# A change to a kernel

A Trainium2 kernel in raw Bass. Each change is traced through the code before it is run; then its result is given, and at the end why.

## The inputs

From the reference program:

~~~python
kernel_name = 'mk_macaron_d2_jaxref_r8_a08d59'
~~~

The reference program's inputs, by name, type and shape:

~~~text
L0_attn_x: float32 [8, 256, 256]
L0_attn_W_in: float32 [1024, 256]
L0_attn_conv_w: float32 [512, 4]
L0_attn_conv_b: float32 [512]
L0_attn_Wx: float32 [160, 512]
L0_attn_dt_ln_w: float32 [128]
L0_attn_b_ln_w: float32 [16]
L0_attn_c_ln_w: float32 [16]
L0_attn_Wdt: float32 [512, 128]
L0_attn_dt_bias: float32 [512]
L0_attn_A: float32 [512, 16]
L0_attn_D: float32 [512]
L0_attn_Wout: float32 [256, 512]
L0_ffn_gate_w: float32 [16, 256]
L0_ffn_w13: float32 [16, 352, 256]
L0_ffn_w2: float32 [16, 256, 176]
L0_ffn_sw13: float32 [704, 256]
L0_ffn_sw2: float32 [256, 352]
L1_attn_Wq: float32 [256, 256]
L1_attn_bq: float32 [256]
L1_attn_Wk: float32 [256, 256]
L1_attn_bk: float32 [256]
L1_attn_Wv: float32 [256, 256]
L1_attn_bv: float32 [256]
L1_attn_Wo: float32 [256, 256]
L1_attn_bo: float32 [256]
L1_ffn_SU_ug: float32 [256]
L1_ffn_SU_dp: float32 [1024]
L1_ffn_Wscale_ug: float32 [2048]
L1_ffn_Wscale_dp: float32 [256]
L1_ffn_W_up: float32 [1024, 256]
L1_ffn_W_gate: float32 [1024, 256]
L1_ffn_W_down: float32 [256, 1024]
~~~

## The kernel

This version passes the check below. Parts that the changes do not touch are left out, as marked.

~~~python
from contextlib import ExitStack
import numpy as np
import concourse.bass as bass
from concourse import mybir
F32 = mybir.dt.float32
F32R = mybir.dt.float32r
ALU = mybir.AluOpType
ACT = mybir.ActivationFunctionType
AX_X = mybir.AxisListType.X
P = 128
BATCH, SEQ, HID = 8, 256, 256
TOK = BATCH * SEQ
TILES = TOK // P
CHUNK = 512
NCH = TOK // CHUNK
KB = HID // P
EPS = 1e-5
NEXP, TOPK, EINT = 16, 6, 176
FEAT = NEXP * EINT + 2 * EINT
MOE_TILES = -(-FEAT // P)
MOE_G = 5
ONES_ROW = NEXP
INTER = 1024
FFN_TILES = INTER // P
# ... lines 25 to 27 left out
HEADS, HD = 16, 16
HSLOT = 32
HGRP = P // HSLOT
NGRP = HEADS // HGRP
MASKED = -1e30
class Sem:
    def __init__(self, k, name, per=0, credit=0, passes=0, total=0):
        self.per, key = per, k.kind + name
        if key in k.used:
            self.sem, self.base = k.used[key]
        else:
            self.sem, self.base = k.ctx.enter_context(k.nc.semaphore(key)), credit
            if credit:
                k.credits.append(self)
        k.used[key] = self.sem, self.base + (total or passes * per)
    def wait(self, eng, count, it=0):
        v = it * self.per + (count + self.base)
        if isinstance(v, int) and v <= 0:
            return
        eng.wait_ge(self.sem, v)
    def __rmatmul__(self, ins):
        ins.then_inc(self.sem, 1)
        return ins
class Kern:
    def __init__(self, nc, ctx):
        self.nc, self.ctx, self.kind, self.credits, self.used = nc, ctx, "", [], {}
        self.base = 20480
        self.psum = ctx.enter_context(nc.psum_tensor("psum", [P, 8, 512], F32))
        self.X = self.keep("X", [P, TILES, HID])
        self.xH = self.keep("xnT_hi", [P, KB, TOK], F32R)
        self.xL = self.keep("xnT_lo", [P, KB, TOK], F32R)
        self.acc_at = self.base
        self.accT = self.keep("accT", [P, KB, TOK])
        self.gate = self.keep("gate_table", [64, TOK], F32R)
        self.ident = self.keep("ident", [P, P])
        self.xst = self.keep("x_stage", [P, 2, 2, HID])
        self.st6 = self.keep("bn6", [P, 2, 2, 6])
        self.mv = self.keep("mean_var", [P, 2, 2, 2])
        self.rs = self.keep("rstd", [P, 2, 2])
        self.half = self.keep("minus_half", [P, 16])
        self.gw = self.keep("gate_w_raw", [P, KB, NEXP])
        self.gwp = self.keep("gate_w_parts", [P, KB, 2 * NEXP], F32R)
        self.lgT = self.keep("logitsT_parts", [2 * NEXP, CHUNK])
        self.fold = self.keep("add_parts", [2 * NEXP, NEXP])
        self.lg = self.keep("logits", [P, TILES, NEXP])
        self.ex = self.keep("exps", [P, TILES, NEXP])
        self.mx = self.keep("top8", [P, TILES, 8])
        self.rest = self.keep("not_chosen", [P, TILES, NEXP])
        self.red = self.keep("row_stats", [P, TILES])
        self.red2 = self.keep("row_stats2", [P, TILES])
        self.s_const = Sem(self, "const")
        self.s_init = Sem(self, "init")
        self.s_half = Sem(self, "half")
        self.s_own = Sem(self, "own")
        self.arena = self.base
    def own(self, e):
        e.sem_inc(self.s_own.sem, 1)
    def at(self, name, shape, dt, off):
# ... lines 86 to 90 left out
class Arena:
    def __init__(self, k, tag):
        self.k, self.tag, self.off = k, tag, k.arena
    def new(self, name, shape, dt=F32, over=None):
        off = self.off if over is None else over
        t = self.k.at(self.tag + name, shape, dt, off)
        end = off + -(-4 * int(np.prod(shape[1:])) // 32) * 32
        if over is None:
            self.off = end
        return t
def three(e, out, wH, wL, xH, xL, start, stop):
    e.matmul(out, wH, xH, start=start, stop=False)
    e.matmul(out, wH, xL, start=False, stop=False)
    return e.matmul(out, wL, xH, start=False, stop=stop)
class Tail:
    def __init__(self, k, tag, entry=False, last=False, route=False):
        self.k, self.entry, self.last, self.route = k, entry, last, route
        k.kind = "tail_"
        self.src_ready = None
        self.src = None
        if not entry:
            self.s_back = Sem(k, "back", 2, passes=NCH)
            self.s_add = Sem(k, "add", 2, credit=1, passes=NCH)
        if last:
            self.s_store = Sem(k, "store")
            return
        self.s_st = Sem(k, "bnst", 4, passes=NCH)
        self.s_ag = Sem(k, "bnag", 4, passes=NCH)
        self.s_ve = Sem(k, "vareps", 2, passes=NCH)
        self.s_rs = Sem(k, "rstd", 2, passes=NCH)
        self.s_xs = Sem(k, "xs", 2, passes=NCH)
        self.s_fw = Sem(k, "fw", 2, passes=NCH)
        self.s_xH = Sem(k, "xH", 2, credit=1, passes=NCH)
        self.s_xL = Sem(k, "xL", 2, credit=1, passes=NCH)
        if entry:
            self.s_in = [Sem(k, f"in{c}") for c in range(NCH)]
        if route:
            self.n = NCH if entry else 1
            self.r_lgT = Sem(k, "r_lgT", 1, passes=NCH)
            self.r_lgTs = Sem(k, "r_lgTs", 1, passes=NCH)
            self.r_lg = Sem(k, "r_lg", 1, passes=NCH)
            self.r_v = Sem(k, "r_v", 8 + 8 * self.n, passes=NCH // self.n)
            self.r_ex = Sem(k, "r_ex", 1, passes=NCH // self.n)
# ... lines 134 to 139 stand in the diff
        self.s_xH.wait(e, 2, c)
        self.s_xL.wait(e, 2, c)
        if self.route:
            self.r_cH.wait(e, 1, c)
            self.r_cL.wait(e, 1, c)
    def idle(self, e, c):
# ... lines 146 to 149 left out
        if self.route:
            self.r_cH.wait(e, 0, c)
            self.r_cL.wait(e, 0, c)
    def pe(self, e, c, slot):
        k, p = self.k, slot // 2
        if slot in (0, 2) and not self.entry:
            if slot == 0:
# ... lines 157 to 167 left out
        if slot in (1, 3) and not self.last:
# ... lines 169 to 184 left out
        if slot in (1, 3) and not self.last:
# ... lines 186 to 228 left out
    def choose(self, e, c, bank):
# ... lines 230 to 232 left out
        def step(ins, wait=True):
# ... lines 234 to 237 left out
        over = red.unsqueeze(2).broadcast_to([P, t, NEXP])
# ... lines 239 to 266 left out
    def sync(self, e):
        for c in range(NCH):
            self.s_add.wait(e, 2, c)
            e.dma_start(self.out[c * CHUNK:(c + 1) * CHUNK, :].rearrange("(n p) f -> p n f", p=P),
                        self.k.X[:, 4 * c:4 * c + 4, :]).then_inc(self.s_store.sem, 16)
        e.wait_ge(self.s_store.sem, 16 * NCH)
    def pool(self, e, c, slot):
        if slot in (0, 2) and not self.last:
# ... lines 275 to 280 left out
    def add(self, e, c, p):
        rows = self.k.X[:, bass.ds(c * 4 + 2 * p, 2), :]
# ... lines 283 to 310 left out
    def low(self, e, c, p):
# ... lines 312 to 316 left out
        e.tensor_tensor(k.xL[:, :, cols], self.bank(p).rearrange("p (k t) -> p k t", k=KB),
                        k.xH[:, :, cols].bitcast(F32), ALU.subtract) @ self.s_xL
    def dve(self, e, c, slot):
        p = slot // 2
        if slot in (0, 2):
# ... lines 322 to 324 left out
        if slot in (1, 3):
            self.low(e, c, p)
        if slot == 5:
            self.choose(e, c, self.bank())
        if slot == 6:
# ... lines 330 to 337 stand in the diff
        S = NCH * G
        self.S = S
        self.s_raw = [Sem(k, f"raw{i}", 32 if rows is not None else 16, passes=groups) for i in range(G)]
        self.s_wH = Sem(k, "wH", G, passes=groups)
        self.s_wL = Sem(k, "wL", G, passes=groups)
        self.s_gu = Sem(k, "gu", S, passes=groups)
        self.s_cb = Sem(k, "cb", S, passes=groups)
        self.s_dn = Sem(k, "dn", S, credit=G, passes=groups)
        self.s_silu = Sem(k, "silu", S, passes=groups)
        self.s_hH = Sem(k, "hH", S, passes=groups)
        self.s_t = Sem(k, "t", S, credit=2, passes=groups)
        self.s_h = Sem(k, "h", S, passes=groups) if rows is not None else None
        self.s_hL = Sem(k, "hL", S, credit=2, passes=groups)
        self.s_acc = Sem(k, "acc", 4, credit=1, passes=groups)
        self.s_zero = Sem(k, "zero", total=1)
# ... lines 353 to 367 stand in the diff
        if not last:
            with e.Fori(0, self.NG - 1) as g:
                for s in range(1, self.S):
                    step(g, s, False)
                step(g + 1, 0, False)
        for s in range(1, self.S):
            step(self.NG - 1, s, True)
    def tails(self, fn, e, s, late=0):
# ... lines 376 to 396 stand in the diff
                for t in range(self.G):
                    self.s_wH.wait(e, t + 1, g)
                    self.s_wL.wait(e, t + 1, g)
                    nxt = g * self.G + (self.G + t)
                    e.dma_start(self.raw[:, t, :], self.pack[bass.ds(nxt, 1), :, :].rearrange("o p n -> (o p) n")).then_inc(self.s_raw[t].sem, 16)
                    if self.rows is not None:
                        e.dma_start(self.raws[:, t, :], self.rows[bass.ds(nxt, 1), :, :].rearrange("o p n -> (o p) n")).then_inc(self.s_raw[t].sem, 16)
        if self.tail.last:
            self.tail.sync(e)
# ... lines 406 to 412 stand in the diff
            for slot in (0, 2):
                self.tail.pool(e, c, slot)
# ... lines 415 to 420 stand in the diff
        self.s_t.wait(e, s - 1, g)
        cols = slice(c * CHUNK, (c + 1) * CHUNK)
        for half in range(2):
            for kb in range(KB):
                w = slice((half * KB + kb) * P, (half * KB + kb + 1) * P)
                m = three(e, k.psum[:, b + half, :], self.wH[:, t, w], self.wL[:, t, w],
                          k.xH[:, kb, cols], k.xL[:, kb, cols], kb == 0, kb == KB - 1)
        m @ self.s_gu
    def cb(self, e, g, s):
        if self.rows is None:
            return
        c, t = divmod(s, self.G)
        e.matmul(self.k.psum[:, 4, :], self.rw[:, t, :], self.k.gate[:, c * CHUNK:(c + 1) * CHUNK],
                 start=True, stop=True) @ self.s_cb
    def down(self, e, g, s):
        c, t = divmod(s, self.G)
# ... lines 437 to 440 left out
        for ob in range(KB):
            w = slice(2 * KB * P + ob * P, 2 * KB * P + (ob + 1) * P)
            m = three(e, self.k.psum[:, 5 + ob, :], self.wH[:, t, w], self.wL[:, t, w],
# ... lines 444 to 454 stand in the diff
            elif not last:
                self.gu(e, g + 1, 0)
            self.down(e, g, s)
            if s + 1 < self.S:
                self.cb(e, g, s + 1)
            elif not last:
                self.cb(e, g + 1, 0)
            if last:
# ... lines 463 to 468 stand in the diff
        e.activation(self.wH[:, t, :], self.raw[:, t, :], ACT.Copy) @ self.s_wH
    def split_lo(self, e, g, t):
        if self.rows is not None:
            self.s_raw[t].wait(e, self.s_raw[t].per, g)
            self.s_dn.wait(e, t + 1 - self.G, g)
            e.tensor_copy(self.rw[:, t, :], self.raws[:, t, :])
        self.s_wH.wait(e, t + 1, g)
        e.tensor_tensor(self.wL[:, t, :], self.raw[:, t, :], self.wH[:, t, :].bitcast(F32),
                        ALU.subtract) @ self.s_wL
    def splits(self, fn, e, g, s, last):
        if s < self.G - 1:
            fn(e, g, s + 1)
        elif s == self.S - 1 and not last:
# ... lines 482 to 488 stand in the diff
            self.s_gu.wait(e, s + 1, g)
            self.s_hL.wait(e, s - 1, g)
            e.activation(self.hb[:, b, :], self.k.psum[:, 2 * b, :], ACT.Silu) @ self.s_silu
            (self.s_h or self.s_t).wait(e, s + 1, g)
            self.s_dn.wait(e, s - 1, g)
            e.activation(self.hH[:, b, :], self.hb[:, b, :], ACT.Copy) @ self.s_hH
# ... lines 495 to 505 stand in the diff
            cols = slice(c * CHUNK, (c + 1) * CHUNK)
            e.scalar_tensor_tensor(k.accT[:, :, cols], k.psum[:, 5:5 + KB, :], 0.5,
                                   k.accT[:, :, cols], ALU.mult, ALU.add) @ self.s_acc
        def step(g, s, last):
            b, (c, t) = s % 2, divmod(s, self.G)
            tail = self.tail if last and c and t < 5 else None
            self.splits(self.split_lo, e, g, s, last)
# ... lines 513 to 529 left out
            self.s_dn.wait(e, s - 1, g)
            e.tensor_tensor(self.hL[:, b, :], self.hb[:, b, :], self.hH[:, b, :].bitcast(F32),
                            ALU.subtract) @ self.s_hL
            if tail and t in (1, 3):
                tail.stats(e, c - 1, t // 2)
            if tail and t in (2, 4):
                tail.low(e, c - 1, t // 2 - 1)
# ... lines 537 to 543 stand in the diff
    def wait(self, eng, count, c):
        self.sem.wait(eng, self.shift + c + count)
class Entry:
# ... lines 547 to 549 left out
    def __init__(self, k, x, tail, prep):
        self.k, self.x, self.tail, self.prep = k, x, tail, prep
    def sync(self, e):
        for c in range(NCH):
            e.dma_start(self.k.X[:, 4 * c:4 * c + 4, :],
                        self.x[c * CHUNK:(c + 1) * CHUNK, :].rearrange("(n p) f -> p n f", p=P)
                        ).then_inc(self.tail.s_in[c].sem, 16)
    def tensor(self, e):
        t, ps = self.tail, self.k.psum
        def route(c):
# ... lines 560 to 602 left out
class Scan:
    def __init__(self, k, tag, ins, before, tail):
        self.k, self.ins, self.before, self.tail = k, ins, before, tail
# ... lines 606 to 648 left out
        self.s_o = Sem(k, "o", 1)
        self.s_fin = Sem(k, "fin", 1)
        self.s_v = Sem(k, "v", 14)
        self.s_load = Sem(k, "load")
        self.s_wh, self.s_wl = Sem(k, "wh"), Sem(k, "wl")
        self.s_one = Sem(k, "one")
        tail.src_ready, tail.src = self.s_fin, lambda c: self.fin
        a = Arena(k, tag)
        new = a.new
        self.wcols = [KB * 2 * IN, IB * XP, IN, IB * HID]
        total = sum(self.wcols)
        self.wH, self.wL = new("w_hi", [P, total], F32R), new("w_lo", [P, total], F32R)
        self.u = new("u", [P, IB, CHUNK])
        self.sg = new("silu_gate", [P, IB, CHUNK])
        at = a.off
# ... lines 664 to 666 left out
        at = a.off
        self.dA = new("decay", [P, 2, IB, CHUNK])
        small = Arena(k, tag)
        small.off = at
# ... lines 671 to 675 left out
        assert small.off <= a.off
        at = a.off
        self.st = [new(f"state{i}", [P, IB, CHUNK]) for i in range(self.NBUF)]
        self.raw = new("w_raw", [P, total], over=at)
        self.Bs = new("B_all", [P, 2, CHUNK])
        self.bc = new("BC", [64, CHUNK], F32R)
        self.fin = new("out", [P, KB, CHUNK], over=at + 3 * 4 * IB * CHUNK)
        self.cw, self.cb = new("conv_w", [P, IB, KCONV]), new("conv_b", [P, IB])
        self.lnw = [new("dt_ln", [P, 1]), new("bc_ln", [2 * NST, 1])]
        self.mean = [new("mean_ts", [P, P]), new("mean_bc", [2 * NST, 2 * NST])]
        self.eps = new("eps", [P, 1])
        self.dtb, self.A, self.D = new("dt_bias", [P, IB]), new("A", [P, IB, NST]), new("D", [P, IB])
# ... lines 688 to 693 stand in the diff
    NBUF = 4
    NORM = (RANK, 2 * NST)
    def weight(self, n, cols):
# ... lines 697 to 703 stand in the diff
        pre(0, lambda a, b: None)
        with e.Fori(0, NCH - 1) as c:
# ... lines 706 to 714 stand in the diff
            e.dma_start(self.raw[:, at:at + n], i[w]).then_inc(self.s_load.sem, 16)
            at += n
        for dst, name in ((self.cw, "conv_w"), (self.cb, "conv_b"), (self.lnw[0], "dt_ln"),
# ... lines 718 to 723 stand in the diff
        k = self.k
        self.before.ready(e, NCH - 1)
        e.memset(self.mean[0][:], 1.0 / RANK) @ self.s_one
        e.memset(self.eps[:], EPS) @ self.s_one
        def pre(c, tail):
# ... lines 729 to 736 left out
            e.memset(self.dA[:].rearrange("p a b (s t) -> p (a b s) t", t=SEQ)[:, :, 0], 0.0) @ self.s_dz
# ... lines 738 to 743 left out
        def main(c, more):
# ... lines 745 to 750 left out
                                self.Bs[:, n % 2, :].unsqueeze(1).broadcast_to([P, IB, CHUNK]),
                                ALU.mult) @ self.s_m1
# ... lines 753 to 761 stand in the diff
                w = self.weight(0, slice(kb * 2 * IN + m * P, kb * 2 * IN + (m + 1) * P))
                x = three(e, ps[:, bank, :], *w, k.xH[:, kb, cols], k.xL[:, kb, cols], kb == 0, kb == KB - 1)
            x @ self.s_in
        def x_proj(c, ib, rows=(0, 1)):
            self.s_ul.wait(e, ib + 1, c)
            for i in rows:
                a, n = ((0, RANK), (RANK, 2 * NST))[i]
                w = self.weight(1, slice(ib * XP + a, ib * XP + a + n))
# ... lines 770 to 777 left out
        def pre(c, tail):
# ... lines 779 to 814 left out
        def main(c, more):
# ... lines 816 to 836 left out
            for ib in range(IB):
                self.s_yl.wait(e, ib + 1, c)
                for ob in range(KB):
                    w = self.weight(3, slice(ib * HID + ob * P, ib * HID + (ob + 1) * P))
                    x = three(e, ps[:, 4 + ob, :], *w, self.uH[:, ib, :], self.uL[:, ib, :],
                              ib == 0, ib == IB - 1)
                if ib == IB - 1:
# ... lines 844 to 857 stand in the diff
            e.activation(self.u[:, m, :], self.u[:, m, :], ACT.Silu) @ self.s_u
            self.s_u.wait(e, m + 1, c)
            e.activation(self.uH[:, m, :], self.u[:, m, :], ACT.Copy) @ self.s_uh
# ... lines 861 to 863 left out
        def conv_in(c, m):
# ... lines 865 to 867 left out
            e.activation(self.hpad[:, m, :, KCONV - 1:], ps[:, m, :].rearrange("p (s t) -> p s t", s=2),
                         ACT.Copy) @ self.s_hp
            e.activation(self.u[:, m, :], ps[:, m, :], ACT.Identity, bias=self.cb[:, m:m + 1],
                         scale=self.cw[:, m, KCONV - 1:KCONV]) @ self.s_cv
        def pre(c, tail):
# ... lines 873 to 919 left out
        def main(c, more):
# ... lines 921 to 934 left out
            for m in range(IB):
                self.s_yg.wait(e, m + 1, c)
                e.activation(self.uH[:, m, :], self.u[:, m, :], ACT.Copy) @ self.s_yh
                if more and m:
                    conv_in(c + 1, m - 1)
            self.s_o.wait(e, 1, c)
            e.activation(self.fin[:], ps[:, 4:6, :], ACT.Copy) @ self.s_fin
            if more:
# ... lines 943 to 957 stand in the diff
                            ALU.subtract) @ sem
        def conv(c, m):
# ... lines 960 to 962 left out
            for tap in range(KCONV - 1):
                last = tap == KCONV - 2
                e.scalar_tensor_tensor(um, self.hpad[:, m, :, tap:tap + SEQ], self.cw[:, m, tap:tap + 1],
# ... lines 966 to 968 left out
        def pre(c, tail):
# ... lines 970 to 1011 left out
        def main(c, more):
# ... lines 1013 to 1017 left out
            for n in range(NST):
                st, cb = self.st[n % self.NBUF], ps[:, 5 + 2 * (n % 2), :]
# ... lines 1020 to 1026 left out
                if n < NST - 1:
                    e.tensor_tensor(st[:], st[:], cb.unsqueeze(1).broadcast_to([P, IB, CHUNK]),
                                    ALU.mult) @ self.s_z
                else:
                    for m in range(IB):
                        e.tensor_tensor(st[:, m, :], st[:, m, :], cb, ALU.mult) @ self.s_zb
            for m in range(IB):
# ... lines 1034 to 1036 left out
                self.s_v.wait(e, 10 + m + 1, c)
                e.tensor_tensor(self.u[:, m, :], self.u[:, m, :], self.sg[:, m, :], ALU.mult) @ self.s_yg
# ... lines 1039 to 1045 stand in the diff
        self.k, self.ins, self.before, self.tail = k, ins, before, tail
        k.kind = tag
        U = self.UNITS
        self.s_in = Sem(k, "in", 8)
        self.s_q = Sem(k, "q", 4)
        self.s_k = Sem(k, "k", 4)
        self.s_vT = Sem(k, "vT", 2)
        self.s_vTs = Sem(k, "vTs", 2)
        self.s_vt = Sem(k, "vt", 1)
        self.s_v = Sem(k, "v", 2)
        self.s_S = Sem(k, "S", U)
        self.s_max = Sem(k, "max", U)
        self.s_nm = Sem(k, "nm", U)
        self.s_exp = Sem(k, "exp", U)
        self.s_T = Sem(k, "T", U)
        self.s_pt = Sem(k, "pt", U)
        self.s_pv = Sem(k, "pv", U)
        self.s_rec = Sem(k, "rec", U)
        self.s_pn = Sem(k, "pn", U)
        self.s_oH = Sem(k, "oH", 4)
        self.s_oL = Sem(k, "oL", 4)
        self.s_o = Sem(k, "o", 1)
        self.s_fin = Sem(k, "fin", 1)
# ... lines 1069 to 1096 stand in the diff
            at += n
# ... lines 1098 to 1103 stand in the diff
        self.before.ready(e, NCH - 1)
        e.memset(self.v[:], 0.0) @ self.s_vz
        self.run(e, lambda c, tail: tail(0, 4), lambda c, more: None, self.tail.pool)
    @staticmethod
    def unit(u):
        b, i = divmod(u, 8)
        r, gg = i % HGRP, i // HGRP
# ... lines 1111 to 1117 stand in the diff
            s = 2 * (u % 2)
            if u >= 2:
                self.s_exp.wait(e, u - 1, c)
            for j in range(2):
                n = (j + 1) * P
                for x, (h, g) in enumerate(heads):
                    e.matmul(ps[:, s + j, x * n:(x + 1) * n],
                             self.q[r:r + HSLOT, g, b * SEQ + j * P:b * SEQ + (j + 1) * P],
                             self.kk[r:r + HSLOT, g, b * SEQ:b * SEQ + n], start=True, stop=False)
                    m = e.matmul(ps[:, s + j, (x + 1) * n - P:(x + 1) * n], self.one[:], self.mask[:],
# ... lines 1128 to 1151 left out
        def project(c, which, block, bank, sem):
# ... lines 1153 to 1157 left out
            x @ sem
# ... lines 1159 to 1165 left out
        def pre(c, tail):
# ... lines 1167 to 1184 left out
        def main(c, more):
# ... lines 1186 to 1201 left out
            for ob in range(KB):
                for g in range(NGRP):
                    w = self.weight(3, slice(g * HID + ob * P, g * HID + (ob + 1) * P))
                    x = three(e, ps[:, 4 + ob, :], *w, self.oH[:, g, :], self.oL[:, g, :],
                              g == 0, g == NGRP - 1)
# ... lines 1207 to 1220 stand in the diff
            s = 2 * (u % 2)
            self.s_nm.wait(e, u + 1, c)
            if u >= 3:
                self.s_T.wait(e, u - 2, c)
            for x in range(2):
                e.activation(self.p0[:, u % 3, x, :], ps[:, s, x * P:(x + 1) * P], ACT.Exp,
                             bias=self.nm[:, u % 3, x:x + 1], accum_out=self.sums[:, u % 3, x:x + 1])
                m = e.activation(self.p1[:, u % 3, x, :], ps[:, s + 1, x * SEQ:(x + 1) * SEQ], ACT.Exp,
# ... lines 1229 to 1231 left out
        def out_hi(c, n):
            b, gg = divmod(n, 2)
            self.s_pv.wait(e, 4 * n + 4, c)
            e.activation(self.oH[:, 2 * gg:2 * gg + 2, b * SEQ:(b + 1) * SEQ],
                         ps[:, 6 + gg, :].rearrange("p (x t) -> p x t", x=2), ACT.Copy) @ self.s_oH
# ... lines 1237 to 1241 left out
        def pre(c, tail):
            tail(0, 2)
            for ob in range(KB):
                self.s_vT.wait(e, ob + 1, c)
                e.activation(self.vT[:, ob, :], ps[:, 3 + ob, :], ACT.Identity, bias=self.bv[:, ob:ob + 1]) @ self.s_vTs
# ... lines 1247 to 1249 left out
            for j in range(2):
                e.activation(self.v[:, 2 * j:2 * j + 2, :, 0:HD],
                             ps[:, 5 + j, :].rearrange("p (a h d) -> p a h d", a=2, d=HD), ACT.Copy) @ self.s_v
        def main(c, more):
# ... lines 1254 to 1260 left out
            self.s_o.wait(e, 1, c)
            for ob in range(KB):
                m = e.activation(self.fin[:, ob, :], ps[:, 4 + ob, :], ACT.Identity, bias=self.bo[:, ob:ob + 1])
            m @ self.s_fin
# ... lines 1265 to 1280 stand in the diff
            if u >= 3:
                self.s_exp.wait(e, u - 2, c)
# ... lines 1283 to 1287 left out
        def divide(c, u):
# ... lines 1289 to 1291 left out
            for x in range(2):
                for p, at in ((self.p0, x), (self.p1, 2 + x)):
                    m = e.tensor_scalar(p[:, u % 3, x, :], p[:, u % 3, x, :],
                                        self.rec[:, u % 3, at:at + 1], None, ALU.mult)
# ... lines 1296 to 1303 left out
        def out_lo(c, n):
            b, gg = divmod(n, 2)
            self.s_oH.wait(e, n + 1, c)
            at = (slice(None), slice(2 * gg, 2 * gg + 2), slice(b * SEQ, (b + 1) * SEQ))
            e.tensor_tensor(self.oL[at], ps[:, 6 + gg, :].rearrange("p (x t) -> p x t", x=2),
                            self.oH[at].bitcast(F32), ALU.subtract) @ self.s_oL
        def pre(c, tail):
            tail(0, 1)
            for g in range(NGRP):
                self.s_in.wait(e, NGRP + g + 1, c)
                bank = (6, 0, 1, 2)[g]
                e.scalar_tensor_tensor(self.kk[:, g, :].rearrange("p (s t) -> p s t", s=2),
                                       ps[:, bank, :].rearrange("p (s t) -> p s t", s=2),
                                       self.bk[:, g:g + 1],
                                       self.pat[:, g, :].unsqueeze(1).broadcast_to([P, 2, SEQ]),
# ... lines 1319 to 1322 left out
        def main(c, more):
# ... lines 1324 to 1326 left out
            for u in range(self.UNITS):
# ... lines 1328 to 1330 left out
                    divide(c, u + 1)
                take(c, u)
# ... lines 1333 to 1339 stand in the diff
    DOWN = INTER ** -0.5
    def __init__(self, k, ins, pack, behind):
        self.k, self.ins, self.pack = k, ins, pack
        k.kind = "prep_"
        self.s_load = Sem(k, "load")
        self.s_su = Sem(k, "su")
        self.s_mm = Sem(k, "mm")
        self.s_ev = Sem(k, "ev")
        self.s_bf = Sem(k, "bf")
        self.s_k = Sem(k, "k")
        self.s_out = Sem(k, "out")
        self.s_d = Sem(k, "d")
        arena = Arena(k, "prep_")
        arena.off = behind
        new = arena.new
        self.ug, self.dn = new("ug", [P, KB, 2 * INTER]), new("dn", [P, FFN_TILES, HID])
        self.had = new("had", [P, P])
        self.su, self.sd = new("su", [P, KB]), new("sd", [P, FFN_TILES])
        self.cu, self.cd = new("cu", [P, 2 * INTER]), new("cd", [P, HID])
        self.t1 = new("t1", [P, 2, 512])
        self.sum = new("sum", [P, KB, 512])
        self.k2 = new("k2", [P, self.NB, KB, 512])
        self.d = [new("d", [P, FFN_TILES, HID]), self.dn]
        assert arena.off <= k.nc.sbuf_usable_end, arena.off
    def load(self, e):
        i = self.ins
        for dst, src in ((self.had[:], i["had"]), (self.ug[:], i["ffn_ug"]), (self.dn[:], i["ffn_dn"]),
                         (self.su[:], i["su_ug"]), (self.sd[:], i["su_dp"]),
                         (self.cu[:], i["c_ug"].partition_broadcast(P)),
                         (self.cd[:], i["c_dp"].partition_broadcast(P))):
            e.dma_start(dst, src).then_inc(self.s_load.sem, 16)
    def store(self, e):
        for n in range(self.NB):
            self.s_k.wait(e, 2 * n + 2)
            for kb in range(KB):
                at = ((n // 2) * KB + kb) * P
                e.dma_start(self.pack[4 * (n % 2):4 * (n % 2) + 4, :, at:at + P].rearrange("t p f -> p t f"),
                            self.k2[:, n, kb, :].rearrange("p (t f) -> p t f", f=P)).then_inc(self.s_out.sem, 16)
        self.s_d.wait(e, 7 + FFN_TILES)
        e.dma_start(self.pack[:, :, 2 * KB * P:].rearrange("t p f -> p t f"), self.d[1][:]).then_inc(self.s_out.sem, 16)
        e.wait_ge(self.s_out.sem, 16 * (KB * self.NB + 1))
    def tensor(self, e, n):
        if n == 0:
            e.wait_ge(self.s_load.sem, 16 * 7)
# ... lines 1384 to 1405 left out
    def vector(self, e, n):
        if n == 0:
            e.wait_ge(self.s_load.sem, 16 * 7)
# ... lines 1409 to 1420 left out
    def pool(self, e):
        self.s_ev.wait(e, self.NB + 1)
        for stage, h in enumerate((1, 2, 4)):
# ... lines 1424 to 1427 left out
            e.tensor_tensor(b[:, :, 1, :], a[:, :, 0, :], a[:, :, 1, :], ALU.subtract) @ self.s_d
        self.s_d.wait(e, 6)
        for t in range(FFN_TILES):
            e.tensor_scalar(self.d[1][:, t, :], self.d[1][:, t, :], self.sd[:, t:t + 1], None,
                            ALU.mult) @ self.s_d
        self.s_d.wait(e, 6 + FFN_TILES)
        e.tensor_tensor(self.d[1][:], self.d[1][:], self.cd[:].unsqueeze(1).broadcast_to([P, FFN_TILES, HID]),
                        ALU.mult) @ self.s_d
def program(nc, ins, out, stages=6):
    with ExitStack() as ctx:
        k = Kern(nc, ctx)
        x = ins["x"].rearrange("b s f -> (b s) f")
        tails = [Tail(k, "t0_", entry=True, route=True)]
        pack = nc.dram_tensor("ffn_pack", [FFN_TILES, P, SwiGLU.WCOLS], F32, kind="Internal").ap()
        parts = []
        for n in range(1, stages + 1):
            tails.append(Tail(k, f"t{n}_", last=(n == stages), route=(n == 2 and n < stages)))
# ... lines 1445 to 1451 stand in the diff
                    entry = Entry(k, x, tails[0], prep)
            if n == 2:
                parts.append(Scan(k, "scan_", ins, tails[n - 1], tails[n]))
            if n in (4, 6):
# ... lines 1456 to 1461 stand in the diff
            for s in k.credits:
                e.sem_inc(s.sem, s.base)
            e.dma_start(k.ident[:], ins["ident"]).then_inc(k.s_const.sem, 16)
            e.dma_start(k.gw[:], ins["gate_w"]).then_inc(k.s_const.sem, 16)
            e.dma_start(k.fold[:], ins["add_parts"]).then_inc(k.s_const.sem, 16)
            entry.sync(e)
# ... lines 1468 to 1473 stand in the diff
        def _(e):
            e.memset(k.half[:], -0.5) @ k.s_half
            k.s_half.wait(e, 1)
            moe.zero(e)
            for p in [entry, prep] + parts:
                p.pool(e)
        @block.vector
        def _(e):
            e.memset(k.gate[0:32, :].bitcast(F32), 1.0) @ k.s_init
            e.memset(k.gate[32:64, :].bitcast(F32), 0.0) @ k.s_init
            e.wait_ge(k.s_const.sem, 48)
            e.tensor_copy(k.gwp[:, :, 0:NEXP], k.gw[:]) @ k.s_init
            k.s_init.wait(e, 3)
            e.tensor_tensor(k.gwp[:, :, NEXP:], k.gw[:], k.gwp[:, :, 0:NEXP].bitcast(F32),
                            ALU.subtract) @ k.s_init
            for p in [entry] + parts:
# ... lines 1490 to 1496 left out
        def _(e):
            e.wait_ge(k.s_const.sem, 48)
# ... lines 1499 to 1503 left out
def layout(inputs):
# ... lines 1505 to 1511 left out
    parts = []
# ... lines 1513 to 1522 left out
    rows = np.zeros((full, 64), f32)
    f = np.arange(FEAT)
    expert = np.minimum(f // EINT, ONES_ROW)
    rows[f, expert] = 1.0
# ... lines 1527 to 1541 left out
    slot = (np.arange(HEADS)[:, None] * HSLOT + np.arange(HD)).ravel()
# ... lines 1543 to 1559 left out
    slopes = np.array([first * first ** i for i in range(HEADS)], dtype=f32)
    pat = np.zeros((HEADS * HSLOT, SEQ), f32)
    pat[pos] = -slopes[:, None] * (SEQ - 1 - np.arange(SEQ, dtype=f32))[None, :]
# ... lines 1563 to 1575 left out
def kernel(**inputs):
# ... lines 1577 to 1580 left out
    ins = {n: nc.dram_tensor(n, list(v.shape), mybir.dt.from_np(v.dtype), kind="ExternalInput").ap()
# ... lines 1582 to 1585 left out
~~~

## The check

Each version is built for the chip and then run in the instruction-level simulator with its race detector on. The run must end, and the outputs must be finite and agree with the reference within bounds. A version can fail by a data race, a semaphore race, a deadlock, NaN or inf, wrong values, a read of memory that it has not written, or a refusal by the build. The simulator fills memory that was never written with NaN and refuses most reads of bytes that still belong to an earlier tile. The race detector takes semaphore waits and drains, with what follows from them, as order. Queue order serves between TensorE's matmuls and transposes, except in the row-tile case below; on another engine it does not order a compute instruction's write after an earlier compute instruction's read, whatever the distance. It also counts as data races, when nothing orders them, two engines on one PSUM bank and 32-partition quadrant, reads included; two matmuls from different row tiles of one tiling mode into one bank and quadrant; and two Pool instructions in which different Q7 cores both read or both write the same 16 partitions, the cores being counted from each operand's start partition. A wait on an engine's compute instruction covers its earlier compute instructions. Most reads of SBUF or PSUM bytes last written under another tensor's name are refused, padding included.

## Change 1, to the kernel above

~~~diff
--- before.py
+++ after.py
@@ -134,6 +134,11 @@
             self.r_cT = Sem(k, "r_cT", 1, passes=NCH)
             self.r_cH = Sem(k, "r_cH", 1, credit=1, passes=NCH)
             self.r_cL = Sem(k, "r_cL", 1, credit=1, passes=NCH)
+    def final(self, fn, e, lead=None):
+        for slot in range(7 if self.route else 4):
+            fn(e, NCH - 1, slot)
+            if slot == 1 and lead:
+                lead(e)
     def bank(self, p=1):
         return self.k.psum[:, 6 + p if self.entry else 7, :]
     def ready(self, e, c):
@@ -330,8 +335,13 @@
             self.gates_lo(e, c, self.bank())
 class SwiGLU:
     WCOLS = 2 * KB * P + HID
-    def __init__(self, k, tag, groups, G, pack, rows, before, tail, early=False):
-        self.early = early
+    MOE_END = 4 * MOE_G * (3 * WCOLS + 2 * P) + 4 * 6 * CHUNK
+    FFN_END = 4 * FFN_TILES * 2 * WCOLS + 4 * 6 * CHUNK
+    @staticmethod
+    def ffn_raw_at(k):
+        return (k.nc.sbuf_usable_end - 4 * FFN_TILES * SwiGLU.WCOLS) // 32 * 32
+    def __init__(self, k, tag, groups, G, pack, rows, before, tail):
+        self.prev = self.next = None
         self.k, self.NG, self.G, self.pack, self.rows = k, groups, G, pack, rows
         self.before, self.tail = before, tail
         k.kind = "glu_"
@@ -353,15 +363,19 @@
         tail.src_ready, tail.src = _Shifted(self.s_acc, 4 * (groups - 1)), \
             lambda c: k.accT[:, :, c * CHUNK:(c + 1) * CHUNK]
         a = Arena(k, tag)
-        self.raw = a.new("w_raw", [P, G, self.WCOLS])
-        self.raws = a.new("rows_raw", [64, G, P])
+        if rows is not None:
+            self.raw = a.new("w_raw", [P, G, self.WCOLS])
+            self.raws = a.new("rows_raw", [64, G, P])
+            self.rw = a.new("rows", [64, G, P], F32R)
+        else:
+            self.raw = a.new("w_raw", [P, G, self.WCOLS], over=self.ffn_raw_at(k))
         self.wH = a.new("w_hi", [P, G, self.WCOLS], F32R)
         self.wL = a.new("w_lo", [P, G, self.WCOLS], F32R)
-        self.rw = a.new("rows", [64, G, P], F32R)
         self.end = a.off
         self.hb = a.new("hidden", [P, 2, CHUNK])
         self.hH = a.new("hidden_hi", [P, 2, CHUNK], F32R)
         self.hL = a.new("hidden_lo", [P, 2, CHUNK], F32R)
+        assert a.off - k.arena == (self.FFN_END if rows is None else self.MOE_END)
     def over_groups(self, e, step):
         last = self.NG == 1
         step(0, 0, last)
@@ -376,21 +390,23 @@
         c, t = divmod(s, self.G)
         if c and late <= t < 4 + late:
             fn(e, c - 1, t - late)
-    def after(self, fn, e):
-        for slot in range(4):
-            fn(e, NCH - 1, slot)
-        if self.tail.route:
-            for c in range(NCH):
-                for slot in (4, 5, 6):
-                    fn(e, c, slot)
+    def after(self, fn, e, lead=None):
+        self.tail.final(fn, e, lead)
+    def freed(self, e):
+        self.s_dn.wait(e, self.S, self.NG - 1)
+    def clear(self, e):
+        if self.rows is None:
+            self.prev.before.ready(e, NCH - 1)
+        else:
+            self.prev.freed(e)
     def first(self, e):
         for t in range(self.G):
             e.dma_start(self.raw[:, t, :], self.pack[t]).then_inc(self.s_raw[t].sem, 16)
             if self.rows is not None:
                 e.dma_start(self.raws[:, t, :], self.rows[t]).then_inc(self.s_raw[t].sem, 16)
     def sync(self, e):
-        if not self.early:
-            self.before.ready(e, NCH - 1)
+        if self.prev:
+            self.clear(e)
             self.first(e)
         if self.NG > 1:
             with e.Fori(0, self.NG - 1) as g:
@@ -406,7 +422,7 @@
     def zero(self, e):
         e.memset(self.k.accT[:], 0.0) @ self.s_zero
     def pool(self, e):
-        if not self.early:
+        if self.prev:
             self.before.ready(e, NCH - 1)
             self.zero(e)
         for c in range(NCH):
@@ -415,6 +431,8 @@
     def gu(self, e, g, s):
         c, t = divmod(s, self.G)
         k, b = self.k, 2 * (s % 2)
+        if t == 0:
+            self.before.ready(e, c)
         if c == 0:
             self.s_wH.wait(e, t + 1, g)
             self.s_wL.wait(e, t + 1, g)
@@ -444,11 +462,8 @@
                       self.hH[:, s % 2, :], self.hL[:, s % 2, :], t == 0, t == self.G - 1)
         m @ self.s_dn
     def tensor(self, e):
-        for c in range(NCH):
-            self.before.ready(e, c)
-            if c == 0:
-                self.gu(e, 0, 0)
-                self.cb(e, 0, 0)
+        self.gu(e, 0, 0)
+        self.cb(e, 0, 0)
         def step(g, s, last):
             if s + 1 < self.S:
                 self.gu(e, g, s + 1)
@@ -463,6 +478,12 @@
                 self.tails(self.tail.pe, e, s)
         self.over_groups(e, step)
         self.after(self.tail.pe, e)
+    def lead_act(self, e):
+        self.prev.freed(e)
+        self.split_hi(e, 0, 0)
+    def lead_dve(self, e):
+        self.prev.freed(e)
+        self.split_lo(e, 0, 0)
     def split_hi(self, e, g, t):
         self.s_raw[t].wait(e, self.s_raw[t].per, g)
         self.s_dn.wait(e, t + 1 - self.G, g)
@@ -482,7 +503,8 @@
             fn(e, g + 1, 0)
     def scalar(self, e):
         self.before.ready(e, NCH - 1)
-        self.split_hi(e, 0, 0)
+        if not self.prev:
+            self.split_hi(e, 0, 0)
         def step(g, s, last):
             b = s % 2
             self.splits(self.split_hi, e, g, s, last)
@@ -495,11 +517,12 @@
             if last:
                 self.tails(self.tail.act, e, s, late=1)
         self.over_groups(e, step)
-        self.after(self.tail.act, e)
+        self.after(self.tail.act, e, self.next and self.next.lead_act)
     def vector(self, e):
         k = self.k
         self.before.ready(e, NCH - 1)
-        self.split_lo(e, 0, 0)
+        if not self.prev:
+            self.split_lo(e, 0, 0)
         self.s_zero.wait(e, 1)
         def take(g, c):
             self.s_dn.wait(e, (c + 1) * self.G, g)
@@ -537,7 +560,7 @@
             if s == self.S - 1 and last:
                 take(g, NCH - 1)
         self.over_groups(e, step)
-        self.after(self.tail.dve, e)
+        self.after(self.tail.dve, e, self.next and self.next.lead_dve)
 class _Shifted:
     def __init__(self, sem, shift):
         self.sem, self.shift = sem, shift
@@ -688,6 +711,7 @@
         self.eye = new("state_pick_raw", [64, 2 * NST])
         self.pick = new("state_pick", [64, 2 * NST], F32R)
         assert a.off <= k.nc.sbuf_usable_end, a.off
+        assert at >= SwiGLU.MOE_END + k.arena
         acc = Arena(k, tag)
         acc.off = k.acc_at
         self.uH, self.uL = acc.new("u_hi", [P, IB, CHUNK], F32R), acc.new("u_lo", [P, IB, CHUNK], F32R)
@@ -697,7 +721,7 @@
         at = sum(self.wcols[:n])
         s = slice(at + cols.start, at + cols.stop)
         return self.wH[:, s], self.wL[:, s]
-    def run(self, e, pre, main, fn):
+    def run(self, e, pre, main, fn, lead=None):
         slots = 7 if self.tail.route else 4
         def tail_of(c):
             return lambda a, b: [fn(e, c, slot) for slot in range(a, min(b, slots))]
@@ -706,9 +730,30 @@
             main(c, True)
             pre(c + 1, tail_of(c))
         main(NCH - 1, False)
-        tail_of(NCH - 1)(0, 7)
-    def sync(self, e):
-        self.before.ready(e, NCH - 1)
+        self.tail.final(fn, e, lead)
+    def freed(self, e):
+        self.s_o.wait(e, 1, NCH - 1)
+    def lead_act(self, e):
+        self.prev.freed(e)
+        e.wait_ge(self.s_load.sem, 16 * self.LOADS)
+        n = self.wcols[0]
+        e.activation(self.wH[:, 0:n], self.raw[:, 0:n], ACT.Copy) @ self.s_wh
+    def lead_dve(self, e):
+        self.s_wh.wait(e, 1)
+        n = self.wcols[0]
+        e.tensor_tensor(self.wL[:, 0:n], self.raw[:, 0:n], self.wH[:, 0:n].bitcast(F32),
+                        ALU.subtract) @ self.s_wl
+    def rest_act(self, e):
+        n = self.wcols[0]
+        e.activation(self.wH[:, n:], self.raw[:, n:], ACT.Copy) @ self.s_wh
+    def rest_dve(self, e):
+        n = self.wcols[0]
+        self.s_wh.wait(e, 2)
+        e.tensor_tensor(self.wL[:, n:], self.raw[:, n:], self.wH[:, n:].bitcast(F32),
+                        ALU.subtract) @ self.s_wl
+        self.s_wl.wait(e, 2)
+    LOADS = 13
+    def load(self, e):
         i = self.ins
         at = 0
         for w, n in zip(("W_in", "Wx", "Wdt", "Wout"), self.wcols):
@@ -718,6 +763,7 @@
                           (self.lnw[1], "bc_ln"), (self.dtb, "dt_bias"), (self.A, "A"), (self.D, "D"),
                           (self.eye, "state_pick"), (self.mean[1], "mean_bc")):
             e.dma_start(dst[:], i[name]).then_inc(self.s_load.sem, 16)
+    def sync(self, e):
         if self.tail.last:
             self.tail.sync(e)
     def pool(self, e):
@@ -753,9 +799,7 @@
         self.run(e, pre, main, self.tail.pool)
     def tensor(self, e):
         k, ps = self.k, self.k.psum
-        self.before.ready(e, NCH - 1)
         self.s_wl.wait(e, 1)
-        self.s_one.wait(e, 2)
         def project(c, m, bank):
             cols = bass.ds(c * CHUNK, CHUNK)
             for kb in range(KB):
@@ -844,14 +888,16 @@
                     x @ self.s_o
                 if more:
                     project(c + 1, ib, ib)
+        self.before.ready(e, NCH - 1)
         for m in range(IB):
             project(0, m, m)
+        self.s_wl.wait(e, 2)
+        self.s_one.wait(e, 2)
         self.run(e, pre, main, self.tail.pe)
     def scalar(self, e):
         k, ps = self.k, self.k.psum
         self.before.ready(e, NCH - 1)
-        e.wait_ge(self.s_load.sem, 16 * 13)
-        e.activation(self.wH[:], self.raw[:], ACT.Copy) @ self.s_wh
+        self.rest_act(e)
         self.s_one.wait(e, 2)
         def high(c, m):
             self.s_conv.wait(e, m + 1, c)
@@ -943,15 +989,13 @@
                 conv_in(c + 1, IB - 1)
         for m in range(IB):
             conv_in(0, m)
-        self.run(e, pre, main, self.tail.act)
+        self.run(e, pre, main, self.tail.act, self.next and self.next.lead_act)
     def vector(self, e):
         k, ps = self.k, self.k.psum
         self.before.ready(e, NCH - 1)
-        e.wait_ge(self.s_load.sem, 16 * 13)
+        e.wait_ge(self.s_load.sem, 16 * self.LOADS)
         e.tensor_copy(self.pick[:], self.eye[:])
-        self.s_wh.wait(e, 1)
-        e.tensor_tensor(self.wL[:], self.raw[:], self.wH[:].bitcast(F32), ALU.subtract) @ self.s_wl
-        self.s_wl.wait(e, 1)
+        self.rest_dve(e)
         def low(c, m, high, sem):
             high.wait(e, m + 1, c)
             e.tensor_tensor(self.uL[:, m, :], self.u[:, m, :], self.uH[:, m, :].bitcast(F32),
@@ -1039,7 +1083,7 @@
                 if m:
                     low(c, m - 1, self.s_yh, self.s_yl)
             low(c, IB - 1, self.s_yh, self.s_yl)
-        self.run(e, pre, main, self.tail.dve)
+        self.run(e, pre, main, self.tail.dve, self.next and self.next.lead_dve)
 class Attention:
     UNITS = 16
     def __init__(self, k, tag, ins, before, tail):
@@ -1069,28 +1113,37 @@
         self.s_vz = Sem(k, "vz")
         self.s_load, self.s_wh, self.s_wl = Sem(k, "load"), Sem(k, "wh"), Sem(k, "wl")
         tail.src_ready, tail.src = self.s_fin, lambda c: self.fin
-        new = Arena(k, tag).new
+        a = Arena(k, tag)
+        new = a.new
         self.wcols = [KB * NGRP * P, KB * NGRP * P, KB * HID, NGRP * HID]
         total = sum(self.wcols)
-        self.raw = new("w_raw", [P, total])
         self.wH, self.wL = new("w_hi", [P, total], F32R), new("w_lo", [P, total], F32R)
         self.q, self.kk = new("q", [P, NGRP, CHUNK]), new("k", [P, NGRP, CHUNK])
         self.vT, self.v = new("vT", [P, KB, CHUNK]), new("v", [P, 4, HEADS, HSLOT])
+        self.one = new("ident_r", [P, P], F32R)
+        self.mask = new("mask", [P, P], F32R)
+        self.bqs = new("bq_scaled", [P, NGRP])
+        a.off = max(a.off, SwiGLU.FFN_END + k.arena)
+        at = a.off
+        self.raw = new("w_raw", [P, total])
+        end, a.off = a.off, at
         self.p0, self.p1 = new("p0", [P, 3, 2, P]), new("p1", [P, 3, 2, SEQ])
         self.pt = new("pT", [P, 2, 2, 3 * P])
+        a.off = max(a.off, end)
+        self.pat, self.mraw = new("slopes", [P, NGRP, SEQ]), new("mask_raw", [P, P])
+        self.bq, self.bk = new("bq", [P, NGRP]), new("bk", [P, NGRP])
+        self.bv, self.bo = new("bv", [P, KB]), new("bo", [P, KB])
         self.mx, self.nm = new("max", [P, 3, 4]), new("neg_max", [P, 3, 4])
         self.sums, self.rec = new("sums", [P, 3, 4]), new("recip", [P, 3, 4])
-        self.oH, self.oL = new("o_hi", [P, NGRP, CHUNK], F32R), new("o_lo", [P, NGRP, CHUNK], F32R)
         self.fin = new("out", [P, KB, CHUNK])
-        self.pat = new("slopes", [P, NGRP, SEQ])
-        self.mraw, self.mask = new("mask_raw", [P, P]), new("mask", [P, P], F32R)
-        self.one = new("ident_r", [P, P], F32R)
-        self.bq, self.bk = new("bq", [P, NGRP]), new("bk", [P, NGRP])
-        self.bv, self.bo = new("bv", [P, KB]), new("bo", [P, KB])
-        self.bqs = new("bq_scaled", [P, NGRP])
-    weight, run = Scan.weight, Scan.run
-    def sync(self, e):
-        self.before.ready(e, NCH - 1)
+        acc = Arena(k, tag)
+        acc.off = k.acc_at
+        self.oH, self.oL = acc.new("o_hi", [P, NGRP, CHUNK], F32R), acc.new("o_lo", [P, NGRP, CHUNK], F32R)
+        assert a.off <= SwiGLU.ffn_raw_at(k), a.off
+    LOADS = 10
+    weight, run, freed = Scan.weight, Scan.run, Scan.freed
+    lead_act, lead_dve, rest_act, rest_dve = Scan.lead_act, Scan.lead_dve, Scan.rest_act, Scan.rest_dve
+    def load(self, e):
         i, at = self.ins, 0
         for w, n in zip(("Wq", "Wk", "Wv", "Wo"), self.wcols):
             e.dma_start(self.raw[:, at:at + n], i[w]).then_inc(self.s_load.sem, 16)
@@ -1098,6 +1151,9 @@
         for dst, name in ((self.pat, "slopes"), (self.mraw, "mask"), (self.bq, "bq"), (self.bk, "bk"),
                           (self.bv, "bv"), (self.bo, "bo")):
             e.dma_start(dst[:], i[name]).then_inc(self.s_load.sem, 16)
+    def sync(self, e):
+        self.prev.before.ready(e, NCH - 1)
+        self.load(e)
         if self.tail.last:
             self.tail.sync(e)
     def pool(self, e):
@@ -1111,7 +1167,6 @@
         return b, HSLOT * r, [(g * HGRP + r, g) for g in (2 * gg, 2 * gg + 1)]
     def tensor(self, e):
         k, ps = self.k, self.k.psum
-        self.before.ready(e, NCH - 1)
         self.s_wl.wait(e, 1)
         def scores(c, u):
             b, r, heads = self.unit(u)
@@ -1207,14 +1262,15 @@
             x @ self.s_o
             if more:
                 queries(c + 1, (2, 3))
+        self.before.ready(e, NCH - 1)
         queries(0, range(NGRP))
+        self.s_wl.wait(e, 2)
         self.run(e, pre, main, self.tail.pe)
     def scalar(self, e):
         k, ps = self.k, self.k.psum
         self.before.ready(e, NCH - 1)
-        e.wait_ge(self.s_load.sem, 16 * 10)
-        e.activation(self.wH[:], self.raw[:], ACT.Copy) @ self.s_wh
-        self.s_wl.wait(e, 1)
+        self.rest_act(e)
+        self.s_wl.wait(e, 2)
         self.s_vz.wait(e, 1)
         def exps(c, u):
             b, r, heads = self.unit(u)
@@ -1265,16 +1321,15 @@
             if more:
                 queries(c + 1, (2, 3))
         queries(0, range(NGRP))
-        self.run(e, pre, main, self.tail.act)
+        self.run(e, pre, main, self.tail.act, self.next and self.next.lead_act)
     def vector(self, e):
         k, ps = self.k, self.k.psum
         self.before.ready(e, NCH - 1)
-        e.wait_ge(self.s_load.sem, 16 * 10)
+        e.wait_ge(self.s_load.sem, 16 * self.LOADS)
         e.tensor_copy(self.mask[:], self.mraw[:])
         e.tensor_copy(self.one[:], k.ident[:])
         e.tensor_scalar(self.bqs[:], self.bq[:], HD ** -0.5, None, ALU.mult)
-        self.s_wh.wait(e, 1)
-        e.tensor_tensor(self.wL[:], self.raw[:], self.wH[:].bitcast(F32), ALU.subtract) @ self.s_wl
+        self.rest_dve(e)
         def maxima(c, u):
             s, m = 2 * (u % 2), self.mx[:, u % 3, :]
             self.s_S.wait(e, u + 1, c)
@@ -1333,7 +1388,7 @@
                 if u >= 5 and u % 4 == 1:
                     out_lo(c, u // 4 - 1)
             out_lo(c, 3)
-        self.run(e, pre, main, self.tail.dve)
+        self.run(e, pre, main, self.tail.dve, self.next and self.next.lead_dve)
 class Prep:
     NB = 2 * INTER // 512
     UP = HID ** -0.5
@@ -1445,7 +1500,7 @@
             tails[n].out = out.rearrange("b s f -> (b s) f")
             if n in (1, 3):
                 parts.append(SwiGLU(k, f"moe{n}_", MOE_TILES // MOE_G, MOE_G, ins["moe_pack"],
-                                    ins["gate_rows"], tails[n - 1], tails[n], early=(n == 1)))
+                                    ins["gate_rows"], tails[n - 1], tails[n]))
                 if n == 1:
                     moe = parts[0]
                     prep = Prep(k, ins, pack, moe.end)
@@ -1456,6 +1511,9 @@
                 parts.append(SwiGLU(k, f"ffn{n}_", 1, FFN_TILES, pack, None, tails[n - 1], tails[n]))
             if n == 5:
                 parts.append(Attention(k, "attn_", ins, tails[n - 1], tails[n]))
+            if n > 1:
+                parts[-1].prev, parts[-2].next = parts[-2], parts[-1]
+                parts[-1].next = None
         block = ctx.enter_context(nc.Block())
         @block.sync
         def _(e):
@@ -1468,6 +1526,8 @@
             prep.load(e)
             moe.first(e)
             prep.store(e)
+            for p in parts[1:2]:
+                p.load(e)
             for p in parts:
                 p.sync(e)
         @block.gpsimd
~~~

### Trace

1. The diff, in order.
 - Tail.final: runs the last chunk's slots and calls `lead` after slot 1.
 - SwiGLU constants: MOE_END, FFN_END, `ffn_raw_at`; `early` is replaced by `prev`/`next`.
 - SwiGLU buffers: FFN `raw` moves to the top of SBUF; `raws`, `rw` exist only for MoE.
 - SwiGLU.sync: `clear` replaces `before.ready(e, NCH - 1)` ahead of `first`. This touches the s_raw semaphores.
 - gu: `before.ready(e, c)` at t == 0. The `tensor` prologue loses its loop.
 - lead_act/lead_dve: the first split moves into the previous part's tail.
 - Scan: loads early, weights split in two parts (s_wh, s_wl reach 2), waits moved.
 - Attention: `raw` shares bytes with p0/p1/pt, and o_hi/o_lo go over accT.
 - program: prev/next links; the Scan load is placed after prep.store.

2. Constants. WCOLS = 2*2*128 + 256 = 768. MoE: raw 15360, raws 2560, rw 2560, wH 15360, wL 15360, then 3*4096, which is 63488. MOE_END = 20*(2304 + 256) + 12288 = 63488. FFN: 2*24576 + 12288 = 61440 = FFN_END. Both asserts hold.

3. Attention space. The arena starts at 20480 + 84768 = 105248. New layout: wH+wL 28672, q+k 16384, vT 4096, v 8192, one+mask 1024, bqs 32, which is 58400, raised to 61440. Then max(14336, 15360) gives 76800; slopes, mask_raw and biases reach 81536; four small tiles 81792; fin 85888. The end is 191136. The old layout summed to about 113568, ending near 218816, and it fitted, so `ffn_raw_at` is at least about 194240. `assert a.off <= SwiGLU.ffn_raw_at(k)` holds. Scan's `assert at >= SwiGLU.MOE_END + k.arena` rests partly on left-out lines 664 to 666.

4. Scan's early load. Could it overwrite prep data still in use? prep.store ends with `e.wait_ge(self.s_out.sem, 16 * (KB * self.NB + 1))`, and its stores waited for s_k = 8 and s_d = 7 + 8, the ends of prep's printed chains. Only then does `p.load(e)` run on the same queue. MoE1 stays below arena + 63488, under Scan's `at`. Closed as far as printed.

5. Scan's lead. ACT waits `s_dn.wait(e, self.S, self.NG - 1)`, then 16*13 on s_load, then writes wH over MoE1's raw, raws and rw. PE has by then consumed every split and every cb. DVE waits s_wh ≥ 1, which carries ACT's waits with it, and writes wL. PE takes s_wl ≥ 1 for W_in and s_wl ≥ 2 before the other weights. The counts agree.

6. MoE3 after Scan. `prev.freed` is Scan's s_o for chunk 3, the last output matmul, behind s_yl. MoE raw and raws cover Scan wH and part of wL, read only by PE once they are split; wL[:, 0] at arena + 35840 covers u, whose readers feed s_yl and s_yh. Scan `fin` lies above MOE_END. Ordered.

7. gu(0, 0) now starts earlier on PE. It writes banks 0 and 1 after ready(0), s_wH ≥ 1 and s_wL ≥ 1. Scan's reads of those banks precede s_o. cb(0, 0) uses bank 4, which ACT read for `fin`; PE's tail reads fin behind `src_ready`. gu(0, 1) needs s_wH ≥ 2, which ACT gives only after ready(NCH - 1). No conflict shows here.

8. FFN4's early loads. parts[3].prev is MoE3, and `rows is None`, so `clear` is `self.prev.before.ready(e, NCH - 1)`: the readiness of Scan's tail, already met before MoE3 gets past its second step. The destination bytes are at the top of SBUF, which Scan has left, and MoE3 reaches only arena + 63488. The memory is safe. What of the semaphore that these DMAs raise?

9. SwiGLU sets `k.kind = "glu_"` and makes `Sem(k, f"raw{i}", ...)`. Sem returns `k.used[key]` when the key exists, so MoE3's and FFN4's raw0 to raw4 are the same hardware semaphores, with only the base moved on.

10. Sync queue by hand for MoE3, NG = 5, G = 5, per = 32.
 - Trip g = 0: for t = 0, wait s_wH ≥ 1 and s_wL ≥ 1 of group 0, so both consumers' waits on raw0 are over before the next 32 arrive. That is the proper guard.
 - Trip g = 2: the same, loads of group 3.
 - Last trip g = 3: loads of group 4 issue for t = 0 to 4, 16 for raw and 16 for raws on each raw[t]. The loop ends.
 - MoE3's tail is not last, so sync goes on to FFN4: `clear` passes at once, and `first` adds 16 to raw0 to raw7.

11. The consumers of group 4 are `self.s_raw[t].wait(e, self.s_raw[t].per, g)` with g = 4, so v = base + 160. For t = 0 this wait is issued at s = S - 1 = 19 of group 3, while sync got through after group 3's tile-4 split, made at s = 3. Before FFN4's DMA raw0 holds base + 128 plus what has landed of group 4's two DMAs. With FFN4's 16, base + 160 can be met by weights 16 + FFN4 16 while `raws` is still in flight. Nothing on sync waits for group 4's s_wH or s_wL, or for its DMAs. The Trainium skill's DMA page warns of exactly this: DMAs in flight that share one semaphore can fill the count for each other. Same-queue issue does not order their increments of the shared semaphore.

12. Was this guarded before? The removed `self.before.ready(e, NCH - 1)` waited for tails[3], fed by MoE3's last accumulation, hence after all raw waits. The new line drops that order. The finding stands: increments are unordered with a pending wait for each of raw0 to raw4.

13. Remaining places. Attention loads after tails[3] is ready, above FFN_END and below FFN raw, on its own semaphores. FFN6 loads after tails[4], when FFN4's waits on raw are over. o_hi/o_lo take 8192 each over accT's 16384, written after ready(NCH - 1) of FFN4's tail; FFN6 zeroes accT after tails[5]. No second fault appears.

14. Weighing. The build's sums pass on the printed lines, and the early SBUF writes are ordered. Sharing glu_raw0 to glu_raw4 between MoE3's last group and FFN4's early loads holds on every schedule as missing order, even if the data usually land in time. A semaphore race is the forecast.

Verdict before the run: it fails with a semaphore race (chance of passing: 6 in 100).

### Result

The version failed with a semaphore race.

~~~text
SemaphoreRace: Activation (I-12388) waits for semaphore $126 glu_raw0 >= 320, which can be met by SP (I-352) (incremented it to 304), SP (I-357) (incremented it to 320) and also by SP (I-357) (incremented it to 320), SP (I-428) (incremented it to 336): on hardware the wait may pass after either.
~~~

## Trying a fix

Steps 9 to 12 found it. `glu_raw0 >= 320` is the group 4 wait of MoE3's `split_hi`: 304 and 320 from SP (I-357) are its own count, while 336 from SP (I-428) is FFN4's `first`. The sync queue must first wait for group 4's `s_wH` and `s_wL`.

~~~diff
--- before.py
+++ after.py
@@ -418,4 +418,6 @@
                     if self.rows is not None:
                         e.dma_start(self.raws[:, t, :], self.rows[bass.ds(nxt, 1), :, :].rearrange("o p n -> (o p) n")).then_inc(self.s_raw[t].sem, 16)
+            self.s_wH.wait(e, self.G, self.NG - 1)
+            self.s_wL.wait(e, self.G, self.NG - 1)
         if self.tail.last:
             self.tail.sync(e)
~~~

The two waits put both consumers' last waits on raw0 to raw4 before FFN4's increments. Their counts, base + 25, are MoE3's last; FFN4's first split needs a load issued after them, so it cannot fill them. No deadlock arises, since group 4's loads are already issued. The loads still precede MoE3's end. The risk left is a later fault that this one hid, in Attention's layout or the leads, resting partly on left-out lines. Chance of passing: 82 in 100.

The patched version passed the check.

The run bears out that the waits on `s_wH` and `s_wL` close the race and that no other fault shows; the patched version was not run on a chip. This cures it, but FFN4's loads now wait for group 4's splits, and MoE1 takes waits it does not need. "304 and 320 from SP (I-357)" is false: SP (I-352) made 304. "must first wait" is too strong: semaphores of FFN's own would serve.

## Why change 1 failed

The rule is in the message and in the Trainium skill's DMA page: DMAs in flight on one semaphore can fill each other's count, which on trn2 was observed as stale reads. Before the change, `self.before.ready(e, NCH - 1)` on tails[3] came after MoE3's last accumulation and so protected these waits. A chip could likewise split stale weights; not run.

The trace in hindsight. The forecast was right. Steps 9 to 12 decided it: the shared key, the value base + 160 and the dropped wait on tails[3]. Step 11 illustrated the count with the weights landed and `raws` in flight; the message reports another pairing, and both follow from the same arithmetic. One detail is false: step 5 has the lead write Scan's wH over MoE1's "raw, raws and rw", but `lead_act` writes only `self.wH[:, 0:n]`, which lies inside MoE's `raw`; the s_dn wait frees all three buffers, so the order found in step 5 stands. The sums in steps 2 and 3 recount to 63488, 61440, 105248 and 191136. Steps 5 and 6, on which MoE and Scan buffers overlap, rest on Scan sizes in left-out lines, and step 3 says as much of Scan's assert. The patched version still issues FFN4's loads before MoE3's end, though after its last splits, so its result supports step 8's finding that their memory is safe, from that point on and in the simulator.

To carry over. When a DMA load is moved earlier across parts that reuse a semaphore by name, check for every wait on that semaphore's previous use that the new increments are ordered after the wait or after the increments that it counts, even where the destination bytes are disjoint.
